# A change to a kernel

A Trainium2 kernel in raw Bass. Each change is traced through the code before it is run; then its result is given, and at the end why.

## The inputs

The reference program's inputs, by name, type and shape:

~~~text
L0_attn_x: float32 [4, 1024, 1024]
L0_attn_Wq: float32 [1024, 1024]
L0_attn_Wk: float32 [256, 1024]
L0_attn_Wv: float32 [256, 1024]
L0_attn_Wo: float32 [1024, 1024]
L0_ffn_in_gamma: float32 [1024]
L0_ffn_in_beta: float32 [1024]
L0_ffn_agg_w: float32 [1024, 1024]
L0_ffn_agg_b: float32 [1024]
L0_ffn_pn_gamma: float32 [1024]
L0_ffn_pn_beta: float32 [1024]
L0_ffn_d1_w: float32 [1024, 4096]
L0_ffn_d1_b: float32 [4096]
L0_ffn_d2_w: float32 [4096, 1024]
L0_ffn_d2_b: float32 [1024]
L0_ffn_bc_w: float32 [1024, 1024]
L0_ffn_bc_b: float32 [1024]
L0_ffn_gate_w: float32 [1024, 1024]
L0_ffn_gate_b: float32 [1024]
L0_ffn_out_gamma: float32 [1024]
L0_ffn_out_beta: float32 [1024]
~~~

## The kernel

This version passes the check below. Parts that the changes do not touch are left out, as marked.

~~~python
from contextlib import ExitStack
import concourse.bass as bass
from concourse import mybir
F32 = mybir.dt.float32
F32R = mybir.dt.float32r
ACT = mybir.ActivationFunctionType
ALU = mybir.AluOpType
AX = mybir.AxisListType
P = 128
B, T, C = 4, 1024, 1024
HEADS, KV, HS = 16, 4, 64
WINDOW, SINK = 512, 4
HID = 4096
KB = C // P
TB = T // P
HB = HID // P
BANK = 512
WB = WINDOW // P
WIDE = (WB + 1) * P
NEG = -3.0e38
SCALE = HS ** -0.5
# ... lines 22 to 26 left out
GROUP = HEADS // KV
UNITS = KV * TB
PT_SLOTS = 8
# ... lines 30 to 37 left out
def blocks_of(qb):
    return min(qb + 1, WB + 1)
# ... lines 40 to 44 left out
def ln_statistics(dve, ln, n, src, rows, st, mv):
    for half in range(2):
        last = dve.bn_stats(st[0:rows, half, :], src[:, half * BANK:(half + 1) * BANK])
# ... lines 48 to 57 left out
def ln_apply(dve, ln, n, dst, src, mv, rstd, rows):
    dve.wait_ge(ln.rstd_done, n + 1)
    return dve.tensor_scalar(dst, src, mv[0:rows, 0:1], rstd[0:rows, 0:1], ALU.subtract, ALU.mult)
def prepare_weights(nc, WT, Wq, Wk, Wv):
    SLOTS = 4
    with ExitStack() as ctx:
        def sb(name, shape, dt):
            return ctx.enter_context(nc.sbuf_tensor(name, shape, dt))
        def sem(name):
            return ctx.enter_context(nc.semaphore(name))
        raw = [sb(f"w_raw{s}", [P, C], F32) for s in range(SLOTS)]
        split = [sb(f"w_split{s}", [P, 2, C], F32R) for s in range(SLOTS)]
        ident = sb("w_ident", [P, P], F32)
        turned = [ctx.enter_context(nc.psum_tensor(f"w_turned{s}", [P, C], F32)) for s in range(SLOTS)]
# ... lines 72 to 79 left out
        with nc.Block() as block:
            @block.sync
            def _(sp):
# ... lines 83 to 89 left out
            def _(pool):
                pool.memset(ident[:, :], 0.0).then_inc(zeroed, 1)
                pool.wait_ge(zeroed, 1)
                pool.affine_select(out=ident[:, :], in_=ident[:, :], compare_op=ALU.not_equal, fill=1.0,
                                   base=0, pattern=[[-1, P]], channel_multiplier=1).then_inc(ident_ready, 1)
            @block.tensor
            def _(pe):
                pe.wait_ge(ident_ready, 1)
                for t in range(O0):
# ... lines 99 to 102 left out
                    for c in range(KB):
                        last = pe.transpose(turned[s][:, bass.ts(c, P)], raw[s][:, bass.ts(c, P)], ident[:, :])
                    last.then_inc(transposed, 1)
            @block.scalar
            def _(act):
                for t in range(SLOTS):
                    act.dma_start(raw[t][:, :], source(t)).then_inc(raw_loaded[t], 16)
                for t in range(O0):
# ... lines 111 to 114 left out
                    act.activation(split[s][:, 0, :], turned[s][:, :], ACT.Copy).then_inc(hi_ready, 1)
# ... lines 116 to 118 left out
            def _(dve):
                for t in range(O0):
                    s = t % SLOTS
                    dve.wait_ge(hi_ready, t + 1)
                    dve.tensor_tensor(split[s][:, 1, :], turned[s][:, :], split[s][:, 0, :].bitcast(F32),
                                      ALU.subtract).then_inc(lo_ready, 1)
def unit_of(s):
    return s // TB, s % TB
def has_sink(qb):
    return qb > WB
def turns_of(qb):
    return blocks_of(qb) + has_sink(qb)
def turns_before(u):
    b, s = divmod(u, UNITS)
    whole = sum(turns_of(qb) for qb in range(TB))
    return (KV * b + s // TB) * whole + sum(turns_of(qb) for qb in range(s % TB))
def blocks_before(u):
# ... lines 136 to 141 stand in the diff
    while left >= blocks_of(u % TB):
        left -= blocks_of(u % TB)
        u += 1
    return u
def attend(nc, WT, Y, BC, x, in_gamma, in_beta, agg_w, agg_b, pn_gamma, pn_beta, d1_w, d1_b, d2_w, d2_b,
           bc_w, bc_b):
    with ExitStack() as ctx:
        def sb(name, shape, dt=F32):
            return ctx.enter_context(nc.sbuf_tensor(name, shape, dt))
        def ps(name, cols):
            return ctx.enter_context(nc.psum_tensor(name, [P, cols], F32))
# ... lines 153 to 158 stand in the diff
        k_hi = sb("k_hi", [P, KV, TB, P + SINK], F32R)
        k_lo = sb("k_lo", [P, KV, TB, P + SINK], F32R)
        v = sb("v", [P, TB, KV, HS])
        q = sb("q", [P, GROUP, T], F32R)
        q_hi, q_lo = q[:, 0:GROUP // 2, :], q[:, GROUP // 2:GROUP, :]
        kw = q[:, :, :].rearrange("p h t -> p (h t)").rearrange("p (m n) -> p m n", m=K_TILES)
        probs = sb("probs", [P, 2 * GROUP, WIDTH])
        probs_flat = probs[:, :, :].rearrange("p h n -> p (h n)")
        xn = [probs_flat[:, C * t:C * t + C] for t in range(2)]
        pt = sb("pt", [P, PT_SLOTS, GROUP, P])
        mask = sb("mask", [P, WIDTH])
        mask4 = sb("mask4", [P, WIDE])
        y = [sb(f"y{n}", [P, 2 * P]) for n in range(2)]
        neg_max, row_sum, inv_sum = (sb(n, [P, 2 * GROUP]) for n in ("neg_max", "row_sum", "inv_sum"))
        ident = sb("ident", [P, P])
        fold = sb("fold", [P, 2, B])
        st = [sb(f"st{s}", [P, 2, 6]) for s in range(2)]
        mv = [sb(f"mv{s}", [P, 2]) for s in range(2)]
        rstd = [sb(f"rstd{s}", [P, 2]) for s in range(2)]
        eps_x, eps_ffn, minus_half = sb("eps_x", [P, 1]), sb("eps_ffn", [P, 1]), sb("minus_half", [P, 1])
        fw = [sb(f"fw{s}", [P, 4 * BANK]) for s in range(2)]
        rows = sb("rows", [P, BANK])
        small_rows = sb("small_rows", [P, C + KV * HS])
# ... lines 182 to 190 stand in the diff
        h_pre = sb("h_pre", [P, HB, B])
        cols = sb("cols", [P, HB * B + COLS - B])
        cols_view = cols[:, 0:HB * B].rearrange("p (k b) -> p k b", b=B)
        s_ps = [ps(f"s_ps{n}", 2 * BANK) for n in range(2)]
        t_ps = [ps(f"t_ps{n}", BANK) for n in range(2)]
        o_ps, j_ps = ps("o_ps", BANK), ps("j_ps", BANK)
        f_ps = o_ps
# ... lines 198 to 202 left out
        kw_loaded = sem("kw_loaded")
        fw_loaded = [sem(f"fw_loaded{s}") for s in range(2)]
        y_stored = [sem(f"y_stored{n}") for n in range(2)]
        bc_stored = sem("bc_stored")
        filled, masks_ready, ident_ready, fold_ready = (sem("filled"), sem("masks_ready"), sem("ident_ready"),
                                                        sem("fold_ready"))
# ... lines 209 to 215 stand in the diff
        inv_ready, normed = sem("inv_ready"), sem("normed")
        turned, pt_ready, pv_done, y_ready = sem("turned"), sem("pt_ready"), sem("pv_done"), sem("y_ready")
        fw_used, rows_ready, f_turned = sem("fw_used"), sem("rows_ready"), sem("f_turned")
        summed = sem("summed")
        t_rows_ready, cols_ready = sem("t_rows_ready"), sem("cols_ready")
        hid_turned, hid_ready, gelu_done = sem("hid_turned"), sem("hid_ready"), sem("gelu_done")
# ... lines 222 to 242 left out
        for s in range(2 * TB + 2, UNITS):
            TILES_AT[s] = [s]
        HIDDEN_AT = {TB: 0, 2 * TB: 1}
        SUMS = 2 * TB + UNITS - 2 * TB - 1
# ... lines 247 to 250 left out
        def piece_at(s):
            half, part = divmod(s, 4)
            piece = 2 * half + 2 + part // 2
            return (piece, *FILL[part]) if piece < 4 * KV else None
# ... lines 255 to 257 left out
        def piece_bank(piece):
            return t_ps[1] if piece == 1 else j_ps
        Q_LNS, LNS = 2, TB + 1
        with nc.Block() as block:
            @block.sync
            def _(sp):
                def fw_load(n):
# ... lines 265 to 269 left out
                    dst = fw[n % 2][:, :].rearrange("p (two n) -> p two n", two=2) if two else fw[n % 2][:, :]
                    sp.dma_start(dst, fw_source(n)).then_inc(fw_loaded[n % 2], 16)
# ... lines 272 to 278 left out
                def store_y(b, s):
                    g, qb = unit_of(s)
                    u = UNITS * b + s
                    sp.wait_ge(y_ready, u + 1)
                    sp.dma_start(Y[TB * b + qb, :, 2 * g:2 * g + 2, :],
# ... lines 284 to 300 left out
                for b in range(B):
# ... lines 302 to 305 left out
                    for s in range(UNITS + 2):
                        if 1 <= s < UNITS + 1:
                            for _ in TILES_AT[s - 1]:
                                fw_load(n)
                                n += 1
                        if s % TB in (2, 4) and s < UNITS:
                            g, slot = s // TB, s % TB // 2 - 1
                            sp.wait_ge(q_full, 4 * KV * b + 4 * g + 2 + slot + 1)
                            if g + 1 < KV:
# ... lines 315 to 317 left out
                        if s == UNITS and b + 1 < B:
                            sp.wait_ge(scores_ready, GROUP * UNITS * (b + 1))
# ... lines 320 to 330 left out
                for n in range(2):
                    sp.wait_ge(y_stored[n], 16 * B * UNITS // 2)
            @block.gpsimd
            def _(pool):
                pool.memset(small_rows[:, :], 0.0).then_inc(rows_zeroed, 1)
                pool.memset(ident[:, :], 0.0)
# ... lines 337 to 342 left out
                pool.wait_ge(filled, 1)
                pool.affine_select(out=ident[:, :], in_=ident[:, :], compare_op=ALU.not_equal, fill=1.0,
                                   base=0, pattern=[[-1, P]], channel_multiplier=1).then_inc(ident_ready, 1)
                for m in (mask, mask4):
                    pool.affine_select(out=m[:, 0:P], in_=m[:, 0:P], compare_op=ALU.is_ge, fill=NEG,
                                       base=-1, pattern=[[1, P]], channel_multiplier=-1)
                    pool.affine_select(out=m[:, WB * P:WIDE], in_=m[:, WB * P:WIDE], compare_op=ALU.is_ge, fill=NEG,
# ... lines 350 to 355 stand in the diff
                    for t in range(TB):
                        if t >= 2:
                            pool.wait_ge(x_turned, TB * b + t - 1)
                        elif b:
                            pool.wait_ge(turned, turns_before(UNITS * b - 1))
                        pool.dma_start(xn[t % 2], x[b, bass.ts(t, P), :]).then_inc(x_loaded[t % 2], 16)
                        if t >= 1:
                            ln_rstd(pool, ln, Q_LNS + LNS * b + t - 1, mv[(t - 1) % 2], rstd[(t - 1) % 2], P, eps_x,
                                    minus_half)
                    ln_rstd(pool, ln, Q_LNS + LNS * b + TB - 1, mv[(TB - 1) % 2], rstd[(TB - 1) % 2], P, eps_x,
                            minus_half)
                    ln_rstd(pool, ln, Q_LNS + LNS * b + TB, mv[0], rstd[0], B, eps_ffn, minus_half)
                    pool.wait_ge(v_ready, TB * b + 1)
# ... lines 369 to 381 stand in the diff
                    act.wait_ge(fw_used, tiles)
                    act.activation(rows[:, :], f_ps[:, :], ACT.Copy).then_inc(rows_ready, 1)
                def x_high(b, t):
                    act.wait_ge(x_turned, TB * b + t + 1)
                    act.activation(x_hi[:, :, bass.ts(t, P)], s_ps[t % 2][:, :].rearrange("p (k n) -> p k n", n=P),
                                   ACT.Copy).then_inc(x_hi_ready, 1)
                def v_copy(b, t):
                    act.wait_ge(v_full, TB * b + t + 1)
                    act.activation(v[:, t, :, :], t_ps[0][:, 0:KV * HS].rearrange("p (g d) -> p g d", d=HS),
                                   ACT.Copy).then_inc(v_ready, 1)
                def k_copies(b, n):
                    m, ch = n % 2, n // 2
                    act.wait_ge(k_full, 4 * b + n + 1)
                    for head in range(2):
                        for half in range(2):
                            last = act.activation(k_hi[HS * half:HS * half + HS, 2 * m + head, 4 * ch:4 * ch + 4, 0:P],
                                                  (j_ps, t_ps[1])[m][HS * head:HS * head + HS, :]
                                                  .rearrange("p (k n) -> p k n", n=P), ACT.Copy)
                    last.then_inc(k_hi_ready, 1)
                def q_copies(b, piece):
                    pair, ch = piece % 2, piece // 2 % 2
                    act.wait_ge(q_full, 4 * KV * b + piece + 1)
                    act.activation(q_hi[:, pair, bass.ts(ch, BANK)], piece_bank(piece)[:, :], ACT.Copy
                                   ).then_inc(q_hi_ready, 1)
                def take_turned(b, s, i):
                    _, qb = unit_of(s)
# ... lines 408 to 423 stand in the diff
                    width = blocks_of(qb) * P + (SINK if has_sink(qb) else 0)
                    slot = GROUP * (u % 2) + head
                    act.wait_ge(masked, GROUP * u + head + 1)
                    act.activation(probs[:, slot, 0:width], probs[:, slot, 0:width], ACT.Exp,
# ... lines 428 to 434 stand in the diff
                    for i in range(6):
                        if i < n:
                            take_turned(b, s - 1, i)
                        if i in (1, 2, 4, 5) and s < UNITS:
                            exponentials(b, s, i - 1 - (i > 3))
                    if piece_end(s) is not None and s < UNITS:
                        q_copies(b, piece_end(s))
                for b in range(B):
# ... lines 443 to 448 left out
                            k_copies(b, 0)
                            k_copies(b, 1)
                            if b == 0:
                                copy_rows(AGG_TILES)
                    k_copies(b, 2)
                    k_copies(b, 3)
                    q_copies(b, 0)
# ... lines 456 to 462 stand in the diff
                copy_rows(FW_ALL)
            @block.tensor
            def _(pe):
                pe.wait_ge(ident_ready, 1)
                pe.wait_ge(fold_ready, 1)
                def turn_rows(n):
                    pe.wait_ge(t_rows_ready, n + 1)
                    for k in range(KB):
                        last = pe.matmul(f_cols[:, B * k:B * k + B], small_rows[0:64, bass.ts(k, P)],
                                         ident[0:64, COLS:COLS + B], start=True, stop=True)
                    last.then_inc(f_turned, 1)
                def ffn_tile(n, first, start, stop):
                    pe.wait_ge(fw_loaded[n % 2], 16 * (n // 2) + 16)
                    for j in range(4):
                        last = pe.matmul(f_ps[COLS * j:COLS * j + COLS, :], cols[:, B * first[j]:B * first[j] + COLS],
                                         fw[n % 2][:, bass.ts(j, BANK)], start=start, stop=stop)
# ... lines 479 to 481 left out
                def fold_rows(n):
                    pe.wait_ge(rows_ready, n + 1)
                    if 0 < n < 1 + 3 * B:
                        pe.wait_ge(y_ready, UNITS * (n // 3))
# ... lines 486 to 488 left out
                def turn(b, t):
# ... lines 490 to 492 left out
                    elif b:
                        pe.wait_ge(masked, GROUP * UNITS * b)
                    for c in range(KB):
                        last = pe.transpose(s_ps[t % 2][:, bass.ts(c, P)], xn[t % 2][:, bass.ts(c, P)], ident[:, :])
                    last.then_inc(x_turned, 1)
                def v_proj(b, t):
                    pe.wait_ge(x_lo_ready, TB * b + t + 1)
# ... lines 500 to 506 stand in the diff
                        for xs, wp in ((x_hi, 0), (x_hi, 1), (x_lo, 0)):
                            last = pe.matmul(t_ps[0][:, 0:KV * HS], xs[:, c, bass.ts(t, P)],
                                             w[:, :, wp * C + c * P:wp * C + c * P + P],
                                             start=(c == 0 and xs is x_hi and wp == 0), stop=(c == KB - 1 and xs is x_lo))
                    last.then_inc(v_full, 1)
                def proj(out, weights, ch, a, z):
                    for i in range(a, z):
                        c, m = divmod(i, 3)
                        wp, xs = ((0, x_hi), (0, x_lo), (1, x_hi))[m]
                        last = pe.matmul(out[:, :], weights[:, wp * C + c * P:wp * C + c * P + P],
                                         xs[:, c, bass.ts(ch, BANK)], start=i == 0, stop=i == STEPS - 1)
                    return last
                def k_proj(b, n):
                    m, ch = n % 2, n // 2
                    if n == 0:
                        pe.wait_ge(kw_loaded, 32 * b + 32)
                        if b:
                            pe.wait_ge(y_ready, UNITS * b)
# ... lines 525 to 528 left out
                    proj((j_ps, t_ps[1])[m], kw[:, m, :], ch, 0, STEPS).then_inc(k_full, 1)
                def q_proj(b, piece, a, z):
                    g, ch, pair = piece // 4, piece // 2 % 2, piece % 2
                    if a == 0:
                        if ch == 0:
                            pe.wait_ge(w_loaded[pair], 16 * (KV * b + g) + 16)
                        if piece < 2:
                            pe.wait_ge(k_lo_ready, 4 * b + 3 + piece)
                        else:
                            pe.wait_ge(q_lo_ready, 4 * KV * b + piece)
# ... lines 539 to 541 left out
                def scores(b, s, pair):
                    g, qb = unit_of(s)
                    u = UNITS * b + s
                    n = blocks_of(qb)
                    if s % 4 == 0:
                        pe.wait_ge(q_lo_ready, 4 * KV * b + 2 * (s // 4) + pair + 1)
                    if s == 0 and pair == 0:
                        pe.wait_ge(k_lo_ready, 4 * b + 4)
                    if s == WB + 1 and pair == 0:
                        pe.wait_ge(k_sink_ready, b + 1)
                    if s or pair:
                        pe.wait_ge(masked, GROUP * u + 2 * pair)
                    first = qb - n + 1
                    pieces = [(0, slice(first, first + min(n, WB)), P)]
                    if n > WB:
                        pieces.append((BANK, slice(qb, qb + 1), P + (SINK if has_sink(qb) else 0)))
                    for o, blocks, keys in pieces:
                        width = (blocks.stop - blocks.start) * keys
                        for m, (qs, k) in enumerate(((q_hi, k_hi), (q_hi, k_lo), (q_lo, k_hi))):
                            for head in range(2):
                                h = slice(HS * head, HS * head + HS)
# ... lines 563 to 581 stand in the diff
                    u = UNITS * b + s
                    n = blocks_of(qb)
                    if s == 0:
                        pe.wait_ge(v_ready, TB * b + TB)
                    if u:
                        pe.wait_ge(y_ready, u)
                    pe.wait_ge(summed, sums_before(b, min(s + 2, UNITS)))
# ... lines 589 to 597 stand in the diff
                            lhs, rhs = v_sink[:, g, :], pt_sink[u % 2]
                        for half in range(2):
                            last = pe.matmul(o_ps[HS * half:HS * half + HS, 0:2 * P], lhs, rhs[:, half::2, :],
                                             start=i == 0, stop=i == turns_of(qb) - 1)
                    last.then_inc(pv_done, 1)
                def turn_hidden(b, s, half):
                    pe.wait_ge(rows_ready, 1 + 3 * b + half + 1)
                    pe.wait_ge(y_ready, UNITS * b + s - 1)
                    spread = ident[:, :].rearrange("p (j n) -> p j n", n=COLS)[:, :, 0:B]
                    for i in range(4):
                        last = pe.matmul(f_ps[:, 4 * B * i:4 * B * i + 4 * B], rows[:, bass.ts(i, P)], spread,
                                         start=True, stop=True)
                    last.then_inc(hid_turned, 1)
                def ffn_step(b, s):
                    if UNITS * b + s > 1:
                        pe.wait_ge(y_ready, UNITS * b + s - 1)
# ... lines 614 to 628 left out
                def step(b, s):
                    turns = turns_of(unit_of(s - 1)[1]) if s else 0
                    fill = piece_at(s)
                    a, z = fill[1:] if fill else (0, 0)
                    early = a > 0
                    for i in range(max(turns, GROUP)):
# ... lines 635 to 642 left out
                        if a < z and (early or i >= 2):
                            more = min(z, a + (3 if early else 2))
                            q_proj(b, fill[0], a, more)
                            a = more
                    if a < z:
                        q_proj(b, fill[0], a, z)
# ... lines 649 to 651 left out
                for b in range(B):
# ... lines 653 to 671 left out
                    for s in range(UNITS):
                        step(b, s)
                    for i in range(6):
                        turn_probs(b, UNITS - 1, i)
                        if i < 2 and b + 1 < B:
                            turn(b + 1, i)
                    values(b, UNITS - 1)
# ... lines 679 to 685 left out
            def _(dve):
                dve.wait_ge(ident_ready, 1)
                for ch in range(2):
                    last = dve.tensor_reduce(
                        fold[:, ch, :], ident[:, :].rearrange("p (k c n) -> p c n k", k=2, c=2)[:, ch, 0:B, :], AX.X, ALU.add)
                last.then_inc(fold_ready, 1)
                def scale_cols(gamma, n):
                    dve.wait_ge(f_turned, n + 1)
                    for k in range(KB):
                        last = dve.tensor_scalar(cols_view[:, k, :], f_cols[:, B * k:B * k + B],
                                                 affine[:, gamma, k:k + 1], affine[:, gamma + 1, k:k + 1],
                                                 ALU.mult, ALU.add)
                    last.then_inc(cols_ready, 1)
                def add_rows(n, dst, carry):
                    dve.wait_ge(folded, n + 1)
                    for ch in range(2):
                        part = bass.ts(ch, BANK)
                        out = dst[:, part] if carry is None else rows[COLS * ch:COLS * ch + B, :]
# ... lines 704 to 706 left out
                    if carry is not None:
                        last.then_inc(biased, 1)
                        dve.wait_ge(biased, n)
                        for ch in range(2):
                            part = bass.ts(ch, BANK)
                            dve.tensor_tensor(dst[:, part], carry[:, part], rows[COLS * ch:COLS * ch + B, :],
# ... lines 713 to 719 left out
                def x_low(b, t):
                    dve.wait_ge(x_hi_ready, TB * b + t + 1)
                    dve.tensor_tensor(x_lo[:, :, bass.ts(t, P)], s_ps[t % 2][:, :].rearrange("p (k n) -> p k n", n=P),
                                      x_hi[:, :, bass.ts(t, P)].bitcast(F32), ALU.subtract).then_inc(x_lo_ready, 1)
                def k_low(b, n):
                    m, ch = n % 2, n // 2
                    dve.wait_ge(k_hi_ready, 4 * b + n + 1)
                    for head in range(2):
                        h = slice(HS * head, HS * head + HS)
                        for half in range(2):
                            last = dve.tensor_tensor(
                                k_lo[HS * half:HS * half + HS, 2 * m + head, 4 * ch:4 * ch + 4, 0:P],
                                (j_ps, t_ps[1])[m][h, :].rearrange("p (k n) -> p k n", n=P),
                                k_hi[h, 2 * m + head, 4 * ch:4 * ch + 4, 0:P].bitcast(F32), ALU.subtract)
                    last.then_inc(k_lo_ready, 1)
                def q_low(b, piece):
                    pair, ch = piece % 2, piece // 2 % 2
                    dve.wait_ge(q_hi_ready, 4 * KV * b + piece + 1)
                    dve.tensor_tensor(q_lo[:, pair, bass.ts(ch, BANK)], piece_bank(piece)[:, :],
                                      q_hi[:, pair, bass.ts(ch, BANK)].bitcast(F32), ALU.subtract
                                      ).then_inc(q_lo_ready, 1)
                def mask_scores(b, s, head):
                    _, qb = unit_of(s)
                    u = UNITS * b + s
                    n = blocks_of(qb) * P
                    width = n + (SINK if has_sink(qb) else 0)
                    m = mask4[:, 0:n] if qb == WB else mask[:, WIDE - n:WIDE - n + width]
                    slot = GROUP * (u % 2) + head
                    if u == 0 and head == 0:
                        dve.wait_ge(masks_ready, 3)
                    dve.wait_ge(scores_ready, GROUP * u + head + 1)
                    dve.tensor_tensor_reduce(out=probs[:, slot, 0:width], in0=s_ps[head % 2][:, 0:width], in1=m,
                                             scale=-SCALE, scalar=-NEG, op0=ALU.add, op1=ALU.min,
                                             accum_out=neg_max[:, slot:slot + 1]).then_inc(masked, 1)
                def invert(b, s, pair):
                    u = UNITS * b + s
                    part = slice(GROUP * (u % 2) + 2 * pair, GROUP * (u % 2) + 2 * pair + 2)
                    dve.wait_ge(exp_done, GROUP * u + 2 * pair + 2)
                    dve.reciprocal(inv_sum[:, part], row_sum[:, part]).then_inc(inv_ready, 1)
                def divide(b, s, head):
                    _, qb = unit_of(s)
                    u = UNITS * b + s
                    width = blocks_of(qb) * P + (SINK if has_sink(qb) else 0)
                    slot = GROUP * (u % 2) + head
                    if head % 2 == 0:
                        dve.wait_ge(inv_ready, 2 * u + head // 2 + 1)
                    dve.tensor_scalar(probs[:, slot, 0:width], probs[:, slot, 0:width], inv_sum[:, slot:slot + 1], None,
                                      ALU.mult).then_inc(normed, 1)
                def take_y(b, s):
                    u = UNITS * b + s
                    dve.wait_ge(pv_done, u + 1)
# ... lines 771 to 776 stand in the diff
                    if b == 0 and half == 0:
                        dve.wait_ge(bias_spread, 1)
                    dve.tensor_tensor(h_pre[:, n:n + 16, :].rearrange("p (j i) r -> p j i r", i=4),
                                      f_ps[:, 0:16 * B].rearrange("p (i j r) -> p j i r", j=4, r=B),
                                      d1_bias_rows[:, n:n + 16, :].rearrange("p (j i) r -> p j i r", i=4),
                                      ALU.add).then_inc(hid_ready, 1)
                def add_sums(b, s):
# ... lines 784 to 801 left out
                def step(b, s):
# ... lines 803 to 806 left out
                    if s in HIDDEN_AT:
                        add_hidden(b, HIDDEN_AT[s])
                    invert(b, s, 0)
                    divide(b, s, 0)
                    divide(b, s, 1)
                    if TILES_AT[s]:
                        add_sums(b, s)
# ... lines 814 to 819 stand in the diff
                        q_low(b, piece_end(s))
                dve.wait_ge(last_loaded, 16)
                ln_statistics(dve, ln, 0, thought, B, st[0], mv[0])
                ln_apply(dve, ln, 0, thought, thought, mv[0], rstd[0], B).then_inc(last_normed, 1)
                dve.wait_ge(last_normed, 1)
                ln_statistics(dve, ln, 1, thought, B, st[1], mv[1])
                ln_apply(dve, ln, 1, t_rows, thought, mv[1], rstd[1], B).then_inc(t_rows_ready, 1)
# ... lines 827 to 833 left out
                for b in range(B):
# ... lines 835 to 855 left out
                    q_low(b, 0)
                    q_low(b, 1)
                    for s in range(UNITS):
                        step(b, s)
                    take_y(b, UNITS - 2)
                    if b + 1 < B:
                        stats(b + 1, 0)
# ... lines 863 to 868 stand in the diff
                    add_rows(1 + b, thought, thought)
                dve.wait_ge(thought_ready, 2 + 2 * B)
                dve.tensor_copy(t_rows, thought).then_inc(t_rows_ready, 1)
                dve.wait_ge(f_turned, 2 + B)
                dve.tensor_copy(cols_view[:, 0:KB, :], f_cols.rearrange("p (k b) -> p k b", b=B)).then_inc(cols_ready, 1)
                dve.wait_ge(bias_loaded, 48)
                add_rows(1 + B, t_rows, None)
def finish(nc, Wo, Y, BC, x, gate_w, gate_b, out_gamma, out_beta, out):
    TILES = B * TB
    with ExitStack() as ctx:
        def sb(name, shape, dt=F32):
            return ctx.enter_context(nc.sbuf_tensor(name, shape, dt))
        def ps(name):
            return ctx.enter_context(nc.psum_tensor(name, [P, C], F32))
        def sem(name):
            return ctx.enter_context(nc.semaphore(name))
        wo = sb("wo", [P, O_TILES, 2, KB, P], F32R)
        g_hi, g_lo = sb("g_hi", [P, KB, C], F32R), sb("g_lo", [P, KB, C], F32R)
        gate_bias, gamma, beta, bc = (sb(n, [P, C]) for n in ("gate_bias", "gamma", "beta", "bc"))
        xt = [sb(f"b_x{s}", [P, C]) for s in range(2)]
        xn = [sb(f"b_xn{s}", [P, C]) for s in range(2)]
        yt = [sb(f"b_y{s}", [P, C]) for s in range(2)]
        x_hi, x_lo = ([sb(f"{n}{s}", [P, KB, P], F32R) for s in range(2)] for n in ("bx_hi", "bx_lo"))
        y_hi, y_lo = sb("by_hi", [P, KB, P], F32R), sb("by_lo", [P, KB, P], F32R)
        a, res = sb("b_a", [P, C]), sb("b_res", [P, C])
        ident = sb("b_ident", [P, P])
# ... lines 895 to 900 left out
        RAW = len(raw)
# ... lines 902 to 911 left out
        xn_ready, turned = sem("b_xn_ready"), sem("b_turned")
# ... lines 913 to 915 left out
        normed, scaled, shifted, sig2_ready = sem("b_normed"), sem("b_scaled"), sem("b_shifted"), sem("b_sig2")
# ... lines 917 to 928 left out
        GROUP = TB // 2
        def tiles(eng, body, start=None):
            with eng.Fori(0, TILES // GROUP - 1) as i:
                if start:
                    start(i)
                for s in range(GROUP):
                    body(GROUP * i + s, s % 2, 2 * i + s // 2, i if s == 0 else None)
            if start:
                start(TILES // GROUP - 1)
            for s in range(GROUP):
                body(TILES - GROUP + s, s % 2, (TILES - GROUP + s) // 2, TILES // GROUP - 1 if s == 0 else None)
        def follows(t, n):
            return not isinstance(t, int) or t + n < TILES
        with nc.Block() as block:
            @block.sync
            def _(sp):
                start_counted(sp, stored, dma=True)
                for s in range(2):
                    sp.dma_start(xt[s][:, :], x_flat[bass.ts(s, P), :]).then_inc(x_loaded[s], 16)
                sp.dma_start(yt[0][:, :], y_rows[0:P, :]).then_inc(y_loaded[0], 16)
                for n in range(WEIGHTS):
                    if n >= RAW:
                        sp.wait_ge(w_lo_ready, n - RAW + 1)
                    src = (gate_w, Wo)[n % 2]
                    sp.dma_start(raw[n % RAW][:, :], src[bass.ts(n // 2, P), :]).then_inc(raw_loaded[n % RAW], 16)
                sp.wait_ge(w_lo_ready, WEIGHTS)
                sp.dma_start(yt[1][:, :], y_rows[bass.ts(1, P), :]).then_inc(y_loaded[1], 16)
                for dst, vec in ((gate_bias, gate_b), (gamma, out_gamma), (beta, out_beta)):
                    sp.dma_start(dst[:, :], vec.partition_broadcast(P)).then_inc(vec_loaded, 16)
                def load_bc(group):
                    if not isinstance(group, int) or group:
                        sp.wait_ge(mixed, after(GROUP * group))
                    sp.dma_start(bc[:, :], bc_rows[bass.ds(group, 1), :].rearrange("a c -> (a c)")
                                 .partition_broadcast(P)).then_inc(bc_loaded, 16)
                def body(t, s, pair, group):
                    if follows(t, 2):
                        sp.wait_ge(y_lo_ready, after(t + 1))
                        sp.dma_start(yt[s][:, :], y_rows[bass.ds(P * (t + 2), P), :]).then_inc(y_loaded[s], 16)
                    sp.wait_ge(res_ready, after(t + 1))
                    if follows(t, 2):
                        sp.dma_start(xt[s][:, :], x_flat[bass.ds(P * (t + 2), P), :]).then_inc(x_loaded[s], 16)
                    sp.dma_start(out_flat[bass.ts(t, P), :], res[:, :]).then_inc(stored, 16)
# ... lines 971 to 973 left out
            def _(pool):
                pool.memset(ident[:, :], 0.0)
# ... lines 976 to 979 left out
                pool.affine_select(out=ident[:, :], in_=ident[:, :], compare_op=ALU.not_equal, fill=1.0,
                                   base=0, pattern=[[-1, P]], channel_multiplier=1).then_inc(ident_ready, 1)
# ... lines 982 to 988 left out
            def _(act):
                for n in range(WEIGHTS):
                    if n % 2 == 0:
                        act.wait_ge(raw_loaded[n % RAW], 16 * (n // RAW) + 16)
                        act.activation(g_hi[:, n // 2, :], raw[n % RAW][:, :], ACT.Copy).then_inc(w_hi_ready, 1)
                    else:
                        act.wait_ge(wo_turned, n // 2 + 1)
                        act.activation(wo_flat(n // 2, 0), wo_ps(n // 2)[:, :], ACT.Copy).then_inc(w_hi_ready, 1)
                def hi_part(dst, src, ready):
                    act.activation(dst[:, :, :].rearrange("p k n -> p (k n)"), src[:, :], ACT.Copy).then_inc(ready, 1)
                act.wait_ge(turned, 1)
# ... lines 1000 to 1002 left out
                def body(t, s, pair, group):
                    act.wait_ge(z_ready, t + 1)
                    act.activation(a[:, :], a[:, :], ACT.Sigmoid).then_inc(sig_ready, 1)
                    if follows(t, 1):
                        act.wait_ge(turned, t + 2)
# ... lines 1008 to 1017 left out
            def _(pe):
                pe.wait_ge(ident_ready, 1)
                def turn(t, s):
                    pe.wait_ge(xn_ready, t + 1)
                    for c in range(KB):
                        last = pe.transpose(x_ps[:, bass.ts(c, P)], xn[s][:, bass.ts(c, P)], ident[:, :])
                    last.then_inc(turned, 1)
                def products(out_, hi, lo, w_hi, w_lo, blocks=range(KB)):
                    for c in blocks:
                        for lhs, rhs in ((hi, w_hi), (hi, w_lo), (lo, w_hi)):
                            for half in range(2):
                                last = pe.matmul(out_[:, bass.ts(half, BANK)], lhs[:, c, :], rhs(c, half),
# ... lines 1030 to 1032 left out
                def gate_part(part):
                    return lambda c, half: part[:, c, bass.ts(half, BANK)]
# ... lines 1035 to 1037 left out
                for n in range(O_TILES):
# ... lines 1039 to 1042 left out
                    for c in range(KB):
                        last = pe.transpose(wo_ps(n)[:, bass.ts(c, P)], raw[i % RAW][:, bass.ts(c, P)], ident[:, :])
# ... lines 1045 to 1058 left out
            def _(dve):
# ... lines 1060 to 1065 left out
                for n in range(WEIGHTS):
                    dve.wait_ge(w_hi_ready, n + 1)
                    if n % 2 == 0:
                        dst, src, hi = g_lo[:, n // 2, :], raw[n % RAW][:, :], g_hi[:, n // 2, :]
                    else:
                        dst, src, hi = wo_flat(n // 2, 1), wo_ps(n // 2)[:, :], wo_flat(n // 2, 0)
                    dve.tensor_tensor(dst, src, hi.bitcast(F32), ALU.subtract).then_inc(w_lo_ready, 1)
                def lo_part(dst, src, hi, hi_ready, n, ready):
                    dve.wait_ge(hi_ready, n)
                    dve.tensor_tensor(dst[:, :, :].rearrange("p k n -> p (k n)"), src[:, :],
# ... lines 1076 to 1080 left out
                def body(t, s, pair, group):
# ... lines 1082 to 1091 left out
                    dve.tensor_tensor(a[:, :], a[:, :], bc[:, :], ALU.mult).then_inc(mixed, 1)
# ... lines 1093 to 1100 left out
                    ln_apply(dve, ln, n, a[:, :], a[:, :], mv[s], rstd[s], P).then_inc(normed, 1)
                    dve.wait_ge(normed, t + 1)
                    dve.tensor_tensor(a[:, :], a[:, :], gamma[:, :], ALU.mult).then_inc(scaled, 1)
# ... lines 1104 to 1106 left out
                    dve.tensor_tensor(a[:, :], a[:, :], res[:, :], ALU.mult).then_inc(silu_done, 1)
                    dve.wait_ge(silu_done, t + 1)
                    dve.wait_ge(out_done, t + 1)
                    dve.tensor_tensor(a[:, :], out_ps[:, :], a[:, :], ALU.mult).then_inc(gated, 1)
# ... lines 1111 to 1115 left out
def program(nc, x, Wq, Wk, Wv, Wo, in_gamma, in_beta, agg_w, agg_b, pn_gamma, pn_beta, d1_w, d1_b, d2_w, d2_b,
            bc_w, bc_b, gate_w, gate_b, out_gamma, out_beta, out):
    WT = nc.dram_tensor("WT", (O0, P, 2 * C), F32, kind="Internal").ap()
    Y = nc.dram_tensor("Y", (B * TB, P, KB, P), F32, kind="Internal").ap()
    BC = nc.dram_tensor("BC", (B, 2, C), F32, kind="Internal").ap()
# ... lines 1121 to 1147 left out
~~~

## The check

Each version is built for the chip and then run in the instruction-level simulator with its race detector on. The run must end, and the outputs must be finite and agree with the reference within bounds. A version can fail by a data race, a semaphore race, a deadlock, NaN or inf, wrong values, a read of memory that it has not written, or a refusal by the build. The simulator fills memory that was never written with NaN and refuses most reads of bytes that still belong to an earlier tile. The race detector takes semaphore waits and drains, with what follows from them, as order. Queue order serves between TensorE's matmuls and transposes, except in the row-tile case below; on another engine it does not order a compute instruction's write after an earlier compute instruction's read, whatever the distance. It also counts as data races, when nothing orders them, two engines on one PSUM bank and 32-partition quadrant, reads included; two matmuls from different row tiles of one tiling mode into one bank and quadrant; and two Pool instructions in which different Q7 cores both read or both write the same 16 partitions, the cores being counted from each operand's start partition. A wait on an engine's compute instruction covers its earlier compute instructions. Most reads of SBUF or PSUM bytes last written under another tensor's name are refused, padding included.

## Change 1, to the kernel above

~~~diff
--- before.py
+++ after.py
@@ -136,6 +136,14 @@
     b, s = divmod(u, UNITS)
     whole = sum(blocks_of(qb) for qb in range(TB))
     return (KV * b + s // TB) * whole + sum(blocks_of(qb) for qb in range(s % TB))
+def turn_two_ago(u, i):
+    i -= 2
+    while i < 0:
+        u -= 1
+        i += turns_of(u % TB)
+    return u, i
+def packed_before(u):
+    return (TB - WB - 1) * (u // TB) + max(0, u % TB - WB - 1)
 def unit_with_block(m):
     whole = sum(blocks_of(qb) for qb in range(TB))
     u, left = TB * (m // whole), m % whole
@@ -153,6 +161,7 @@
         def sem(name):
             return ctx.enter_context(nc.semaphore(name))
         WIDTH = WIDE + SINK
+        SINKS = GROUP * SINK
         x_hi = sb("x_hi", [P, KB, T], F32R)
         x_lo = sb("x_lo", [P, KB, T], F32R)
         w = sb("w", [P, 2, 2 * C], F32R)
@@ -182,9 +191,11 @@
         thought = small_rows[0:B, 0:C]
         t_rows = small_rows[COLS:COLS + B, 0:C]
         bias_rows = small_rows[64:64 + B, 0:C]
-        pt_sink = [small_rows[96:96 + SINK, BANK * n:BANK * n + BANK].rearrange("p (h q) -> p h q", h=GROUP)
+        pt_sink = [small_rows[96:96 + SINKS, BANK * n:BANK * n + BANK].rearrange("p (h q) -> p h q", h=GROUP)
                    for n in range(2)]
-        v_sink = small_rows[96:96 + SINK, C:C + KV * HS].rearrange("p (g d) -> p g d", d=HS)
+        v_sink = small_rows[96:96 + SINKS, C:C + KV * HS].rearrange("p (g d) -> p g d", d=HS)
+        own_head = sb("own_head", [SINKS, GROUP])
+        sink_cols = [sb(f"sink_cols{n}", [P, GROUP, SINK]) for n in range(2)]
         affine = sb("affine", [P, 4, KB])
         d1_bias = sb("d1_bias", [P, HB])
         d1_bias_rows = sb("d1_bias_rows", [P, HB, B])
@@ -209,7 +220,8 @@
         ln = LayerNormStats(sem("ln_stats"), sem("ln_var"), sem("ln_rstd"), sem("ln_eps"), sem("ln_wait_over"))
         xn_ready, x_turned, x_hi_ready, x_lo_ready = sem("xn_ready"), sem("x_turned"), sem("x_hi_r"), sem("x_lo_r")
         k_full, k_hi_ready, k_lo_ready = sem("k_full"), sem("k_hi_r"), sem("k_lo_r")
-        k_sink_ready, v_sink_ready = sem("k_sink_r"), sem("v_sink_r")
+        k_sink_ready, v_sink_ready, own_ready = sem("k_sink_r"), sem("v_sink_r"), sem("own_ready")
+        sinks_packed, sinks_out = sem("sinks_packed"), sem("sinks_out")
         v_full, v_ready = sem("v_full"), sem("v_ready")
         q_full, q_hi_ready, q_lo_ready = sem("q_full"), sem("q_hi_r"), sem("q_lo_r")
         scores_ready, masked, exp_done = sem("scores_ready"), sem("masked"), sem("exp_done")
@@ -350,6 +362,14 @@
                                        base=0, pattern=[[-1, P]], channel_multiplier=1).then_inc(masks_ready, 1)
                 pool.wait_ge(masks_ready, 2)
                 pool.memset(mask4[:, 0:SINK], 0.0).then_inc(masks_ready, 1)
+                pool.memset(own_head[:, :], 1.0).then_inc(own_ready, 1)
+                pool.wait_ge(own_ready, 1)
+                pool.affine_select(out=own_head[:, :], in_=own_head[:, :], compare_op=ALU.is_ge, fill=0.0,
+                                   base=0, pattern=[[-SINK, GROUP]], channel_multiplier=1).then_inc(own_ready, 1)
+                pool.wait_ge(own_ready, 2)
+                pool.affine_select(out=own_head[:, :], in_=own_head[:, :], compare_op=ALU.is_ge, fill=0.0,
+                                   base=SINK - 1, pattern=[[SINK, GROUP]], channel_multiplier=-1
+                                   ).then_inc(own_ready, 1)
                 ln_rstd(pool, ln, 0, mv[0], rstd[0], B, eps_x, minus_half)
                 ln_rstd(pool, ln, 1, mv[1], rstd[1], B, eps_ffn, minus_half)
                 for b in range(B):
@@ -369,13 +389,24 @@
                     pool.wait_ge(ln.rstd_done, Q_LNS + LNS * b + TB + 1)
                     if b:
                         pool.wait_ge(k_sink_ready, b)
-                    pool.tensor_copy(v_sink, v[0:SINK, 0, :, :]).then_inc(v_sink_ready, 1)
-                    pool.wait_ge(v_sink_ready, b + 1)
+                    for head in range(GROUP):
+                        pool.dma_start(v_sink[SINK * head:SINK * head + SINK, :, :], v[0:SINK, 0, :, :]
+                                       ).then_inc(v_sink_ready, 16)
+                    pool.wait_ge(v_sink_ready, 16 * GROUP * (b + 1))
                     pool.wait_ge(k_lo_ready, 4 * b + 2)
                     for k in (k_hi, k_lo):
                         for block_no in range(WB + 1, TB):
                             last = pool.tensor_copy(k[:, :, block_no, P:P + SINK], k[:, :, 0, 0:SINK])
                     last.then_inc(k_sink_ready, 1)
+                    for s in range(UNITS):
+                        u = UNITS * b + s
+                        if has_sink(unit_of(s)[1]):
+                            slots = slice(GROUP * (u % 2), GROUP * (u % 2) + GROUP)
+                            pool.wait_ge(normed, GROUP * u + GROUP)
+                            if u >= 2:
+                                pool.wait_ge(turned, turns_before(u - 1))
+                            pool.tensor_copy(sink_cols[u % 2][:, :, :], probs[:, slots, WIDE:WIDE + SINK]
+                                             ).then_inc(sinks_packed, 1)
             @block.scalar
             def _(act):
                 def copy_rows(tiles):
@@ -408,16 +439,11 @@
                     u = UNITS * b + s
                     bank = t_ps[(turns_before(u) + i) % 2]
                     act.wait_ge(turned, turns_before(u) + i + 1)
-                    if i < blocks_of(qb):
-                        m = blocks_before(u) + i
-                        if m >= PT_SLOTS:
-                            act.wait_ge(pv_done, unit_with_block(m - PT_SLOTS) + 1)
-                        dst, src = pt[:, m % PT_SLOTS, :, :], bank[:, :]
-                    else:
-                        if u >= 2:
-                            act.wait_ge(pv_done, u - 1)
-                        dst, src = pt_sink[u % 2], bank[0:SINK, :]
-                    act.activation(dst, src.rearrange("p (h q) -> p h q", q=P), ACT.Copy).then_inc(pt_ready, 1)
+                    m = blocks_before(u) + i
+                    if m >= PT_SLOTS:
+                        act.wait_ge(pv_done, unit_with_block(m - PT_SLOTS) + 1)
+                    act.activation(pt[:, m % PT_SLOTS, :, :], bank[:, :].rearrange("p (h q) -> p h q", q=P), ACT.Copy
+                                   ).then_inc(pt_ready, 1)
                 def exponentials(b, s, head):
                     _, qb = unit_of(s)
                     u = UNITS * b + s
@@ -428,7 +454,7 @@
                                    bias=neg_max[:, slot:slot + 1], scale=-1.0,
                                    accum_out=row_sum[:, slot:slot + 1]).then_inc(exp_done, 1)
                 def step(b, s):
-                    n = turns_of(unit_of(s - 1)[1]) if s else 0
+                    n = blocks_of(unit_of(s - 1)[1]) if s else 0
                     if s == 2 * TB + 1:
                         act.wait_ge(hid_ready, 2 * b + 2)
                         act.activation(cols_view, h_pre[:, :, :], ACT.Gelu).then_inc(gelu_done, 1)
@@ -456,7 +482,7 @@
                     q_copies(b, 1)
                     for s in range(UNITS):
                         step(b, s)
-                    for i in range(6):
+                    for i in range(WB + 1):
                         take_turned(b, UNITS - 1, i)
                         if i < 2 and b + 1 < B:
                             x_high(b + 1, i)
@@ -500,7 +526,8 @@
                     if t == 0:
                         pe.wait_ge(vw_loaded, 32 * b + 32)
                         if b:
-                            pe.wait_ge(pt_ready, turns_before(UNITS * b))
+                            pe.wait_ge(pt_ready, blocks_before(UNITS * b))
+                            pe.wait_ge(sinks_out, packed_before(UNITS * b))
                     else:
                         pe.wait_ge(v_ready, TB * b + t)
                     for c in range(KB):
@@ -563,19 +590,29 @@
                                 last = pe.matmul(s_ps[head][:, o:o + width], qs[h, pair, bass.ts(qb, P)],
                                                  k[h, g, blocks, 0:keys], start=m == 0, stop=m == 2)
                     last.then_inc(scores_ready, 2)
+                def wait_taken(u, i):
+                    if i < blocks_of(u % TB):
+                        pe.wait_ge(pt_ready, blocks_before(u) + i + 1)
+                    else:
+                        pe.wait_ge(sinks_out, packed_before(u) + 1)
                 def turn_probs(b, s, i):
                     _, qb = unit_of(s)
                     u = UNITS * b + s
                     if i == 0:
                         pe.wait_ge(normed, GROUP * u + GROUP)
                     if turns_before(u) + i >= 2:
-                        pe.wait_ge(pt_ready, turns_before(u) + i - 1)
+                        wait_taken(*(turn_two_ago(u, i)))
                     if s == 0 and i == 0:
                         pe.wait_ge(v_ready, TB * b + TB)
-                    rows_ = P if i < blocks_of(qb) else SINK
+                    if i == blocks_of(qb):
+                        pe.wait_ge(sinks_packed, packed_before(u) + 1)
+                        pe.transpose(t_ps[(turns_before(u) + i) % 2][0:SINKS, 0:P],
+                                     sink_cols[u % 2][:, :, :].rearrange("p h k -> p (h k)"), ident[:, :]
+                                     ).then_inc(turned, 1)
+                        return
                     for head in range(GROUP):
-                        last = pe.transpose(t_ps[(turns_before(u) + i) % 2][0:rows_, bass.ts(head, P)],
-                                            probs[:, GROUP * (u % 2) + head, P * i:P * i + rows_], ident[:, :])
+                        last = pe.transpose(t_ps[(turns_before(u) + i) % 2][:, bass.ts(head, P)],
+                                            probs[:, GROUP * (u % 2) + head, P * i:P * i + P], ident[:, :])
                     last.then_inc(turned, 1)
                 def values(b, s):
                     g, qb = unit_of(s)
@@ -589,9 +626,9 @@
                     if s + 1 in HIDDEN_AT:
                         pe.wait_ge(hid_ready, 2 * b + HIDDEN_AT[s + 1] + 1)
                     if s == WB + 1:
-                        pe.wait_ge(v_sink_ready, b + 1)
+                        pe.wait_ge(v_sink_ready, 16 * GROUP * (b + 1))
                     for i in range(turns_of(qb)):
-                        pe.wait_ge(pt_ready, turns_before(u) + i + 1)
+                        wait_taken(u, i)
                         if i < n:
                             lhs, rhs = v[:, qb - n + 1 + i, g, :], pt[:, (blocks_before(u) + i) % PT_SLOTS, :, :]
                         else:
@@ -771,6 +808,19 @@
                     if u >= 2:
                         dve.wait_ge(y_stored[u % 2], 16 * (u // 2))
                     dve.tensor_copy(y[u % 2][:, :], o_ps[:, 0:2 * P]).then_inc(y_ready, 1)
+                def take_sinks(b, s):
+                    _, qb = unit_of(s)
+                    u = UNITS * b + s
+                    n = turns_before(u) + blocks_of(qb)
+                    if u == WB + 1:
+                        dve.wait_ge(own_ready, 3)
+                    dve.wait_ge(turned, n + 1)
+                    if u >= 2:
+                        dve.wait_ge(pv_done, u - 1)
+                    dve.tensor_tensor(pt_sink[u % 2],
+                                      t_ps[n % 2][0:SINKS, 0:P].unsqueeze(1).to_broadcast([SINKS, GROUP, P]),
+                                      own_head[:, :].unsqueeze(2).to_broadcast([SINKS, GROUP, P]),
+                                      ALU.mult).then_inc(sinks_out, 1)
                 def add_hidden(b, half):
                     n = 16 * half
                     dve.wait_ge(hid_turned, 2 * b + half + 1)
@@ -814,6 +864,8 @@
                     mask_scores(b, s, 2)
                     mask_scores(b, s, 3)
                     invert(b, s, 1)
+                    if s and has_sink(unit_of(s - 1)[1]):
+                        take_sinks(b, s - 1)
                     divide(b, s, 2)
                     divide(b, s, 3)
                     if piece_end(s) is not None:
@@ -863,6 +915,7 @@
                         normalise(b + 1, 0)
                         stats(b + 1, 1)
                         normalise(b + 1, 1)
+                    take_sinks(b, UNITS - 1)
                     take_y(b, UNITS - 1)
                     if b == 0:
                         dve.wait_ge(bias_loaded, 32)
~~~

### Trace

1. Hunks in order.
   - New helpers `turn_two_ago` and `packed_before`, and `SINKS` = 16.
   - `pt_sink` and `v_sink` grow from 4 to 16 partitions (96:112 of `small_rows`). New buffers are `own_head` [16,4] and two `sink_cols` [128,4,4].
   - Semaphores `own_ready`, `sinks_packed`, `sinks_out`.
   - Pool builds `own_head`, fills `v_sink` by four DMAs, and packs the sink probabilities of each sink unit.
   - ACT drops its sink turn, so `pt_ready` now counts blocks only.
   - PE: the `v_proj` wait, `wait_taken`, a single 16-row transpose, and the waits in `values`.
   - DVE: `take_sinks`, in `step` and after the unit loop.

2. Space. Main buffers per partition: x_hi and x_lo 65536, w 16384, k_hi and k_lo 33792, v 8192, q 16384, probs 20608, pt 16384, masks 5136, y 2048, ident 512, fw 16384, rows 2048, small_rows 5120. Together 208528. affine, d1_bias, d1_bias_rows and h_pre add 1280. `cols` adds about 624 with COLS = 32, which the four-way `(j n)` split of 128 supports. The statistics and scalar tensors add about 268. The total is near 210700. The new buffers add 16 + 128 = 144, giving about 210844 against about 208 KiB. Rounding the small tensors to 32 bytes adds a few hundred at most. It fits.

3. Arithmetic. Does the packed form give the old product? Transposing `p (h k)` puts head h, key k in row 4h+k. `own_head` keeps 1 where p-4h >= 0 and 3+4h-p >= 0, so row 5 has its 1 at h=1. `pt_sink[p,h,q]` is then the probability for p's own head and 0 for the others. `v_sink` repeats the four keys at 96+4h. Summing 16 rows gives each head its four terms. Multiplying by 0 or 1 is exact here, and the inputs are finite probabilities. The values agree.

4. Pool setup. Memset, wait 1, select, wait 2, select: three increments. DVE's wait `own_ready, 3` is made at u=5, the first sink unit. All three instructions touch partitions 0-15, one Q7 core. The `small_rows` memset precedes the one counted by `own_ready`, so that wait also orders it before DVE's `pt_sink` write, and `filled` orders it before the DMAs.

5. `v_sink` DMAs. Source `v[0:4,0]` is ready by `v_ready, TB*b+1`. Four DMAs share one semaphore: can a partial count pass? The waits ask for 64*(b+1), exactly the full sum, and the next four are issued only after Pool's own wait, so 64 means all four have landed. At b=1, does a DMA overwrite rows PE still reads? `v_ready` 9 comes after `v_full` 9, whose matmuls follow `values(0,31)` on PE. Does ACT overwrite `v[:,0]` while a DMA reads it? PE's wait of 64 at s=5 precedes the `v_full` that ACT needs. Both are closed.

6. Packing. For u=5, Pool waits for normed 24 and turned `turns_before(4)`=10, then reads columns 640:644 of slots 4..7. DVE next writes those columns at u=7. PE's `turn_probs(0,5,5)` waits `sinks_packed` 1. The exact places of `scores` are in omitted lines, but the printed end of the batch leaves only unit 31's turns after `step(31)`, so unit 5's turns belong to step 6. `scores_ready` for unit 7 therefore carries the Pool read. `sink_cols[1]` is rewritten at u=7 after turned `turns_before(6)`, which includes unit 5's sixth turn.

7. `xn` overlays slots 0..3, and Pool's x DMA follows its own read of unit 30. Queue order is not enough. The wait `turned, turns_before(UNITS * b - 1)` includes unit 30's sink transpose, which waited for the pack. Unit 31 uses slots 4..7, starting at column 2576, beyond the overlay's 2048. Closed.

8. Counts. Each head group has qb 5, 6, 7, so `packed_before(7)`=2, `packed_before(13)`=3 and `packed_before(32)`=12. `turn_two_ago(9,0)` goes -2, then -1 in unit 8, then 5 in unit 7, so it waits for `sinks_out` 3. `turn_two_ago(8,0)` gives (7,4), a block and a `pt_ready` wait. `turn_two_ago(1,1)` gives (0,0). ACT still waits for `turned` by all turns and advances `pt_ready` by blocks. `range(WB + 1)` covers unit 31's five blocks.

9. PSUM. DVE reads quadrant 0 of `t_ps[n%2]` after turned n+1. Could PE or ACT be there? PE writes that bank at turn n+2, after `sinks_out`. ACT's read of turn n-2 finished before turn n was written, and turn n+1 is in the other bank. `v_proj` waits for both counts; `k_proj` waits for `y_ready, UNITS*b`, issued after `take_sinks(31)`. No bank meets two engines.

10. `pt_sink[u%2]` is rewritten after pv_done u-1, so unit u-2's values have finished. PE reads it after `wait_taken(u,5)`. Removing ACT's branch leaves no reader behind it. The K=16 operands still start at partition 96, inside the row strip the K=4 operands used, so the row tile is unchanged.

11. Deadlock in a middle step, s=6. DVE runs the masks and `invert(6,1)`, then waits for unit 5's sixth turn before `divide(6,2)`. That turn needs ACT's taking of block 3 and Pool's pack after normed 24, given in step 5. It does not need unit 6's divisions. Might a `q_proj` before it need step 6's final `q_low`? The start waits for the preceding piece. `piece_end` is omitted, but scores at s=4 need piece 3, worked on in steps 2 and 3, so its `q_low` must fall by the end of step 3; the same pattern puts the others at the end of their own two steps. `values(5)` needs `sinks_out` only after the turns. No cycle appears.

12. Batch end. Pool packs unit 31 after normed 128, which step 31 supplies, then loads x. DVE's `normalise(b+1,1)` needs Pool's second rstd, after `x_turned` of tile 0. PE gives that after `turn_probs(31,0)` and before turn 1, whose two-ago wait (30,5) was met in DVE step 31. PE's turn 5 needs no `take_sinks(31)`, which comes after the normalisations. The chain runs forward. At b=3 those loads are skipped.

13. Legality. `take_sinks` has one PSUM input, one SBUF input and an SBUF output at partition 96, so neither the PSUM input limit nor the quadrant warning applies. Zero steps lie in free dimensions. Pool copies SBUF to SBUF on matching partitions, and the DMAs are plain copies. The transpose writes [16,128] fp32 in one bank, and DVE reads just those 16 rows. Whether the builder takes the broadcast calls is not shown by printed code, but the resulting patterns are three-dimensional and ordinary.

14. Weighing. No fault was found in counts, lifetimes, banks or space. The riskiest new access is Pool's read of `probs`, which shares bytes with the next `xn` load and with unit u+2. PE's `sinks_packed` wait before the counted transpose closes it, along with `turned, turns_before(UNITS * b - 1)`. The remaining doubt lies in omitted scheduling lines. The forecast is a pass.

Verdict before the run: it passes the check (chance of passing: 85 in 100).

### Result

The version passed the check. It also gave the right result on a Trainium2 chip.

## Why change 1 passed

A near version failed with a semaphore race:

~~~text
SemaphoreRace: PE (I-7032) waits for semaphore $158 pt_ready >= 131, which can be met by Activation (I-2079) (incremented it to 131) and also by DVE (I-16494) (incremented it to 132): on hardware the wait may pass after either.
~~~

From that version to this one:

~~~diff
--- before.py
+++ after.py
@@ -137,4 +137,10 @@
     whole = sum(blocks_of(qb) for qb in range(TB))
     return (KV * b + s // TB) * whole + sum(blocks_of(qb) for qb in range(s % TB))
+def turn_two_ago(u, i):
+    i -= 2
+    while i < 0:
+        u -= 1
+        i += turns_of(u % TB)
+    return u, i
 def packed_before(u):
     return (TB - WB - 1) * (u // TB) + max(0, u % TB - WB - 1)
@@ -216,5 +222,5 @@
         k_full, k_hi_ready, k_lo_ready = sem("k_full"), sem("k_hi_r"), sem("k_lo_r")
         k_sink_ready, v_sink_ready, own_ready = sem("k_sink_r"), sem("v_sink_r"), sem("own_ready")
-        sinks_packed = sem("sinks_packed")
+        sinks_packed, sinks_out = sem("sinks_packed"), sem("sinks_out")
         v_full, v_ready = sem("v_full"), sem("v_ready")
         q_full, q_hi_ready, q_lo_ready = sem("q_full"), sem("q_hi_r"), sem("q_lo_r")
@@ -521,5 +527,6 @@
                         pe.wait_ge(vw_loaded, 32 * b + 32)
                         if b:
-                            pe.wait_ge(pt_ready, turns_before(UNITS * b))
+                            pe.wait_ge(pt_ready, blocks_before(UNITS * b))
+                            pe.wait_ge(sinks_out, packed_before(UNITS * b))
                     else:
                         pe.wait_ge(v_ready, TB * b + t)
@@ -584,4 +591,9 @@
                                                  k[h, g, blocks, 0:keys], start=m == 0, stop=m == 2)
                     last.then_inc(scores_ready, 2)
+                def wait_taken(u, i):
+                    if i < blocks_of(u % TB):
+                        pe.wait_ge(pt_ready, blocks_before(u) + i + 1)
+                    else:
+                        pe.wait_ge(sinks_out, packed_before(u) + 1)
                 def turn_probs(b, s, i):
                     _, qb = unit_of(s)
@@ -590,5 +602,5 @@
                         pe.wait_ge(normed, GROUP * u + GROUP)
                     if turns_before(u) + i >= 2:
-                        pe.wait_ge(pt_ready, turns_before(u) + i - 1)
+                        wait_taken(*(turn_two_ago(u, i)))
                     if s == 0 and i == 0:
                         pe.wait_ge(v_ready, TB * b + TB)
@@ -617,5 +629,5 @@
                         pe.wait_ge(v_sink_ready, 16 * GROUP * (b + 1))
                     for i in range(turns_of(qb)):
-                        pe.wait_ge(pt_ready, turns_before(u) + i + 1)
+                        wait_taken(u, i)
                         if i < n:
                             lhs, rhs = v[:, qb - n + 1 + i, g, :], pt[:, (blocks_before(u) + i) % PT_SLOTS, :, :]
@@ -809,5 +821,5 @@
                                       t_ps[n % 2][0:SINKS, 0:P].unsqueeze(1).to_broadcast([SINKS, GROUP, P]),
                                       own_head[:, :].unsqueeze(2).to_broadcast([SINKS, GROUP, P]),
-                                      ALU.mult).then_inc(pt_ready, 1)
+                                      ALU.mult).then_inc(sinks_out, 1)
                 def add_hidden(b, half):
                     n = 16 * half
~~~

The easy place to break was the end of a batch, where ACT's last block copy and DVE's `take_sinks(b, UNITS - 1)` can finish in either order. Inside the steps, `invert(b, s, 1)` waits for `exp_done` of head 3. ACT issues that exponential after `take_turned` of block 4, so the copy comes first. The tail has no such wait.

Each head group makes 33 turns (30 blocks, 3 sinks), so `turns_before(31)` is 126. In the near version ACT's last block raises `pt_ready` to 131 and DVE's sink to 132, the message's two values. The PE wait is likely the one at i = 4 in `values(0, 31)`. Turn 5 waited only up to turn 3's copy (130), so DVE could supply the 131 while `pt` block 4 was unwritten.

Here DVE ends with `.then_inc(sinks_out, 1)`. `wait_taken` asks for `pt_ready` 120, which only ACT increments, and for `sinks_out` 12, which only DVE increments. The two-ago wait and the `v_proj` wait are split likewise. The rule comes from the message: a wait must not be one that can be met by an increment it did not count and that is ordered neither after the wait nor after the increments it counted.

The trace in hindsight. The forecast was right. Step 8 came nearest to the deciding point: it recounts `pt_ready` as blocks only and places the sinks on `sinks_out`, with 3, 12 and the two-ago cases correct. It never asks whether two engines could meet one wait, so the reason for two semaphores goes unstated; step 14 ranks the `probs` read as riskiest instead. Steps 6 and 11 rest partly on left-out scheduling lines, and step 4's `filled` on an omitted increment. The result settles those doubts for this version, and step 13's about the broadcast calls.

To carry over. When part of a counted sequence moves to another engine, check every wait on the old shared semaphore for unordered increments, especially in the loop's tail where an ordering wait present in the steps may be missing. A separate semaphore per engine needs each wait recounted.
